# A change to a kernel

A Trainium2 kernel in raw Bass. Each change is traced through the code before it is run; then its result is given, and at the end why.

## The inputs

The reference program's inputs, by name, type and shape:

~~~text
L0_attn_x: float32 [4, 1024, 128]
L0_attn_Wq: float32 [128, 512]
L0_attn_Wkv: float32 [128, 1024]
L0_attn_Wout: float32 [512, 128]
L0_attn_lambda_q1: float32 [32]
L0_attn_lambda_k1: float32 [32]
L0_attn_lambda_q2: float32 [32]
L0_attn_lambda_k2: float32 [32]
L0_attn_gamma: float32 [64]
L0_ffn_sim_matrix: float32 [128, 16]
L0_ffn_gates: float32 [16]
L0_ffn_q_proj: float32 [16, 128, 64]
L0_ffn_k_proj: float32 [16, 128, 64]
L0_ffn_v_proj: float32 [16, 128, 64]
L0_ffn_o_proj: float32 [16, 64, 128]
~~~

## The kernel

This version passes the check below. Parts that the changes do not touch are left out, as marked.

~~~python
import math
from contextlib import ExitStack
import numpy as np
import concourse.bass as bass
from concourse import mybir
F32 = mybir.dt.float32
F16 = mybir.dt.float16
BF16 = mybir.dt.bfloat16
U32 = mybir.dt.uint32
ALU = mybir.AluOpType
ACT = mybir.ActivationFunctionType
AX = mybir.AxisListType
P = 128
B, T, C = 4, 1024, 128
NT = T // P
H, D = 8, 32
DV = 2 * D
G = H // 2
STEPS = B * G
UNITS = 16
ITERS = STEPS // 2
SLOTS = 2 * UNITS
HALF = T // 2
LAMBDA_INIT = 0.8 - 0.6 * math.exp(-0.3)
QSCALE = D ** -0.5
RMS_EPS = 1e-8
LN_EPS = 1e-5
SCALE_V = 640
TRANS_LAG = 3
RMS_AFTER = 5
PV_LAG = 11
PV_END = PV_LAG + NT - 1
COPY_LAG = PV_END
ROWS_LAG = COPY_LAG + 1
SQUARE_LAG = ROWS_LAG + 1
STAT_LAG = SQUARE_LAG + 1
NORM_LAG = STAT_LAG + 3
COLS_LAG = NORM_LAG + 1
PROJECT_LAG = COLS_LAG + 1
TAIL_SLOTS = PROJECT_LAG + 3
PROJ_SLOTS = {5: ("k0", 1), 6: ("k1", 1), 7: ("v1", 0), 13: ("q0", 2), 14: ("q1", 2), 15: ("v0", 1)}
PARTS = ("q0", "q1", "k0", "k1", "v0", "v1")
AHEAD = ("q0", "q1", "k0", "k1", "v0")
FIRST_SLOTS = {0: ("ln", 0), 1: ("ln", 1), 2: ("ln", 2), 3: ("q0", 1), 4: ("q1", 1), 8: ("ln", 3), 9: ("ln", 4), 10: ("ln", 5)}
E, DE = 16, 64
MASKED = -1e30
GATE_LEAST = 1e-12
WSCALE = 64.0
PART2_LAG = 4
EARLY = 3
POOL_BATCHES = (0, 1)
LN2_SLOT = SLOTS
BT = EARLY * NT
RSQ_SHIFT = 2.0 ** 30
RSQ_LEAST = 2.0 ** -64
SPLIT_PRODUCTS = ((0, 0), (0, 1), (1, 0))
def unit_of(s):
    j, u = divmod(s, UNITS)
    return j, j % 2, u // 8, (u // 4) % 2, u % 4, u % 8
def present(half, first, last):
    return not (first and half < 0) and not (last and half > 3)
def half_at(s, lag, first, last):
    half, rest = divmod(s - lag, 8)
    return half if rest == 0 and present(half, first, last) else None
def misc_fill(s, first, last):
    if first and s in FIRST_SLOTS:
        return FIRST_SLOTS[s]
    for stage, lag in (("rows", ROWS_LAG), ("cols", COLS_LAG), ("project", PROJECT_LAG)):
        if (s - lag) % 8 == 0:
            half = half_at(s, lag, first, last)
            return None if half is None else (stage, half)
    if s % UNITS not in PROJ_SLOTS or (first and s < 0):
        return None
    part, ahead = PROJ_SLOTS[s % UNITS]
    step = s // UNITS + ahead
    return None if last and step > 1 else (part, step)
def misc_fill_before(s, first, last):
    for r in range(s - 1, s - UNITS - 1, -1):
        if first and r < 0:
            return (AHEAD[-1], 0)
        if found := misc_fill(r, first, last):
            return found
def block_kernel(nc, x, wq, wkv, wout, lq1, lk1, lq2, lk2, gamma, sim, gates, eq, ek, ev, eo, out):
    ctx = ExitStack()
    with ctx:
        stack_of = {"memory": ctx}
        def sb(name, shape, dt=F32):
            return stack_of["memory"].enter_context(nc.sbuf_tensor(name, shape, dt))
        def ps(name, shape, dt=F32):
            return stack_of["memory"].enter_context(nc.psum_tensor(name, shape, dt))
        def sem(name):
            return ctx.enter_context(nc.semaphore(name))
        resid = sb("resid", [P, B * NT, C])
        xnT = sb("xnT", [P, B * T])
        wo_sb = sb("wo_sb", [P, G, C])
        gcol = sb("gcol", [P, 1])
        ident = sb("ident", [P, P])
        lam_in = sb("lam_in", [P, 4, D])
        lam_pr = sb("lam_pr", [P, 2, D])
        lam = sb("lam", [P, 6])
        stat = sb("stat", [P, 8, B * NT])
        simn = sb("simn", [P, E])
        simn_split = sb("simn_split", [P, 2, E], F16)
        sgate = sb("sgate", [P, E])
        small = sb("small", [P, 8, E])
        iota = sb("iota", [P, E])
        ones = sb("ones", [P, P])
        identb = sb("identb", [P, P], BF16)
        identh = sb("identh", [P, P], F16)
        causal = sb("causal", [P, P], BF16)
        prob1 = sb("prob1", [P, 4, T])
        prob2 = sb("prob2", [P, 4, T])
        x2c = prob2.rearrange("p b (t c) -> p (b t) c", c=C)
        x2sq = prob1
        x2n = xnT.rearrange("p (t c) -> p t c", c=C)
        gs = sb("gs", [P, 8, B * NT])
        part1 = ExitStack()
        stack_of["memory"] = part1
        xg = sb("xg", [P, 2, T])
        wg = sb("wg", [P, 2, 3, P])
        split = sb("split", [P, 4, T], F16)
        qa = sb("qa", [P, 2, 4, T], F16)
        ka = sb("ka", [P, 2, 4, T], F16)
        v_sb = sb("v_sb", [P, 2, NT, P])
        probT = sb("probT", [P, 2, NT, 2, HALF])
        negmax = sb("negmax", [P, 2, 2])
        sums = sb("sums", [P, 4, 2, 8])
        recip2 = sb("recip2", [P, 2])
        ccol = sb("ccol", [P, 4])
        attnT = sb("attnT", [P, HALF])
        attn_both = sb("attn_both", [P, 2, 4, 2, DV])
        attn, attn_sq = attn_both[:, 0, :, :, :], attn_both[:, 1, :, :, :]
        rms_const = sb("rms_const", [P, 2])
        attn_n = sb("attn_n", [P, 4, 2, DV])
        attn_nT = sb("attn_nT", [P, 4, P])
        tl = sb("tl", [P, 12, 8])
        xn_last = attn_both[:, :, :, :, :].rearrange("p n t h d -> p (n t h d)")
        xc_all = probT[:, 0, :, :, :].rearrange("p a b c -> p (a b c)")[:, 0:B * T]
        xn_all = probT[:, 1, :, :, :].rearrange("p a b c -> p (a b c)")[:, 0:B * T]
        xc, xn, xsq = ([f(b) for b in range(B)] for f in (
            lambda b: xc_all[:, b * T:(b + 1) * T], lambda b: xn_all[:, b * T:(b + 1) * T] if b < B - 1 else xn_last, lambda b: prob1[:, b, :]))
        score_ps = ps("score_ps", [P, 2, T])
        trans_ps = ps("trans_ps", [P, 2, 512])
        attn_ps = ps("attn_ps", [P, HALF])
        misc_ps = ps("misc_ps", [P, 512])
        ahead_ps = [score_ps[:, n // 2, n % 2 * HALF:(n % 2 + 1) * HALF] for n in range(4)] + [misc_ps[:, :]]
        part1.close()
        stack_of["memory"] = ctx
        ew = sb("ew", [P, E, 3 * DE])
        eow = sb("eow", [P, E // 2, C])
        x2T = sb("x2T", [P, 2, 2, T], F16)
        gl = sb("gl", [P, 10, B * NT, E])
        top8 = sb("top8", [P, B * NT, 8])
        top8i = sb("top8i", [P, B * NT, 8], U32)
        top2f = sb("top2f", [P, B * NT, 2])
        rw_all = sb("rw_all", [P, B * NT, E])
        xs = sb("xs", [P, 2, E, C])
        ew_split = sb("ew_split", [P, 2, E, 3 * DE], F16)
        eow_split = sb("eow_split", [P, 2, E // 2, C], F16)
        xsT = sb("xsT", [P, 2, 2, E, P], F16)
        kv2 = sb("kv2", [P, NT, 2 * DE])
        kv_first = sb("kv_first", [P, 2 * DE])
        qs = sb("qs", [P, 2, 3, P], F16)
        qkT = sb("qkT", [P, 3, T], F16)
        p2 = sb("p2", [P, 2, T])
        p2T = sb("p2T", [P, NT, P])
        nm2 = sb("nm2", [P, 2])
        sum2 = sb("sum2", [P, 2])
        rec2 = sb("rec2", [P, 2])
        mx = sb("mx", [P, 2, E, DE])
        mxT = sb("mxT", [P, 2, E // 2, P], F16)
        yo = sb("yo", [P, 2, C])
        t_ps = ps("t_ps", [P, 2, 512])
        s2_ps = ps("s2_ps", [P, T])
        qkv_ps = ps("qkv_ps", [P, 512])
        qk_ps = ps("qk_ps", [P, 1024], F16)
        o2_ps = ps("o2_ps", [P, 512])
        y_ps = ps("y_ps", [P, 512])
        x_in, const_in = [sem(f"x_in{b}") for b in range(B)], sem("const_in")
        ident_ok, lam_ok, wo_ok, lam_chain, lam_exp = (sem(n) for n in ("ident_ok", "lam_ok", "wo_ok", "lam_chain", "lam_exp"))
        ln_v, ln_sq, ln_y, ln_T, ln_A, ln_V, ln_late = (sem(n) for n in ("ln_v", "ln_sq", "ln_y", "ln_T", "ln_A", "ln_V", "ln_late"))
        ln_mean_v, ln_mean, ln_centred, ln_scale, ln_normed = (sem(n) for n in ("ln_mean_v", "ln_mean", "ln_centred", "ln_scale", "ln_normed"))
        first_weights, first_stacked = sem("first_weights"), sem("first_stacked")
        step_in = (sem("step_in_even"), sem("step_in_odd"))
        stacked = {"q": sem("q_stacked"), "k": sem("k_stacked")}
        filled = {part: sem("filled_" + part) for part in PARTS}
        high_ok = {"q": sem("q_high_ok"), "k": sem("k_high_ok")}
        low_ok = {"q": sem("q_low_ok"), "k": sem("k_low_ok")}
        v_ok, scaled_P, scaled_V = sem("v_ok"), sem("scaled_P"), sem("scaled_V")
        score_ok, max_ok, exp_ok, rec_ok, c_ok, mix_ok = (sem(n) for n in ("score_ok", "max_ok", "exp_ok", "rec_ok", "c_ok", "mix_ok"))
        trans_ok, pv_ok, attnT_ok = (sem(n) for n in ("trans_ok", "pv_ok", "attnT_ok"))
        probT_ok = (sem("probT_ok_0"), sem("probT_ok_1"))
        rows_ok, attn_copied, stat_ok, rms_v, norm_v = (sem(n) for n in ("rows_ok", "attn_copied", "stat_ok", "rms_v", "norm_v"))
        cols_ok, attn_nT_ok, out_ok, resid_ok = (sem(n) for n in ("cols_ok", "attn_nT_ok", "out_ok", "resid_ok"))
        rms_const_ok = sem("rms_const_ok")
        experts_in = sem("experts_in")
        const2_in, iota_ok, mask_ok = sem("const2_in"), sem("iota_ok"), sem("mask_ok")
        g_top, w_scaled, w_hi, w_lo = sem("g_top"), sem("w_scaled"), sem("w_hi"), sem("w_lo")
        c2_v, c2_a, c2_p = sem("c2_v"), sem("c2_a"), sem("c2_p")
        g_sum, g_mean, g_cP, g_cV, g_sq, g_ss, g_y, g_scale, g_nP, g_nV, g_T, g_A, g_V, g_lg, g_v, g_exp, rw_ok = (
            sem("g_" + n) for n in ("sum", "mean", "centred_P", "centred_V", "sq", "ss", "y", "scale", "normed_P",
                                    "normed_V", "T", "A", "V", "lg", "v", "exp", "rw"))
        (xs_ok, xT_ps, xT_hi, xT_lo, qkv_ok, hi2, lo2, kv_read, kv_first_ok, qkt_ps, qkt_ok, s2_ok, max2, exp2, pT_ps,
         pT_A, pT_V, pv2, rec2_ok, mx_ok, mT_ps, mT_hi, mT_lo, y_ok, y_done) = (sem("p2_" + n) for n in (
            "xs", "xT_ps", "xT_hi", "xT_lo", "qkv", "hi", "lo", "kv_read", "kv_first", "qkt_ps", "qkt", "s", "max", "exp",
            "pT_ps", "pT_A", "pT_V", "pv", "rec", "mx", "mT_ps", "mT_hi", "mT_lo", "y", "y_done"))
        stored = [sem("stored0"), sem("stored1")]
        LNV = 18
        C2V = 12
        GLATE, GNORM, GEXP = 6, 13, 25
        def gate_ps(n, half):
            return (t_ps[:, half, :], s2_ps[:, half * 512:(half + 1) * 512])[n % 2]
        def misc_free(eng, s, it, first, last):
            kind, which = misc_fill_before(s, first, last)
            if kind in PARTS:
                read(eng, kind, 2 * it + which)
            elif kind == "ln":
                eng.wait_ge(ln_late, which + 1)
            elif kind == "rows":
                eng.wait_ge(attn_copied, 2 * (4 * it + which) + 1)
            elif kind == "cols":
                eng.wait_ge(attn_nT_ok, 4 * it + which + 1)
            else:
                eng.wait_ge(resid_ok, 4 * it + which + 1)
        def read(eng, part, j):
            eng.wait_ge(v_ok if part[0] == "v" else low_ok[part[0]], 2 * j + int(part[1]) + 1)
        block = ctx.enter_context(nc.Block())
        @block.sync
        def _(sp):
            def weights(par, column0, done):
                for n, w in enumerate((wq[:, bass.ds(column0, P)], wkv[:, bass.ds(column0, P)],
                                       wkv[:, bass.ds(column0 + H * DV, P)])):
                    sp.dma_start(wg[:, par, n, :], w).then_inc(done, 16)
            sp.dma_start(simn[:, :], sim).then_inc(const2_in, 16)
            sp.dma_start(sgate[:, :], gates.rearrange("(a e) -> a e", a=1).to_broadcast([P, E])).then_inc(const2_in, 16)
            for b in range(B):
                sp.dma_start(resid[:, b * NT:(b + 1) * NT, :],
                             x[b].rearrange("(t p) c -> p t c", p=P)).then_inc(x_in[b], 16)
                if b == 0:
                    weights(0, 0, first_weights)
            weights(1, P, first_weights)
# ... lines 242 to 247 left out
            def load_step(par, token0, column0):
                weights(par, column0, step_in[par])
                sp.dma_start(xg[:, par, :], xnT[:, bass.ds(token0, T)]).then_inc(step_in[par], 16)
            def stack_rows(kind, par, subs, done):
                dst, base, order = {"q": (qa, 0, (0, 0, 1, 1)), "k": (ka, 2, (0, 1, 0, 1))}[kind]
                for sub in subs:
                    for row, part in enumerate(order):
                        sp.dma_start(dst[D * row:D * row + D, par, sub, :],
                                     split[D * sub:D * sub + D, base + part, :]).then_inc(done, 16)
            def stack(kind, par, j, scored=None):
                halves, tiles = 2 * (j + 1), None if scored is None else 2 * scored
                sp.wait_ge(low_ok[kind], halves)
                if scored is not None:
                    sp.wait_ge(score_ok, tiles)
                stack_rows(kind, par, range(4), stacked[kind])
# ... lines 263 to 270 left out
            def two_steps(it, first, last):
                for k in range(2):
                    j = 2 * it + k
                    if not last:
                        token0, column0 = (j + 2) // G * T, (j + 2) % G * P
                        sp.wait_ge(filled["v1"], j + 1)
                        load_step(k, token0, column0)
                    if not (last and k == 1):
                        stack("k", (k + 1) % 2, j + 1, None if first and k == 0 else UNITS * j)
                    if not last:
                        stack("q", k, j + 2, UNITS * (j + 1))
# ... lines 282 to 292 left out
            def store(tile, r):
                sp.wait_ge(y_done, tile + 1)
                sp.dma_start(out_rows[:, bass.ds(tile, 1), :], yo[:, r:r + 1, :]).then_inc(stored[r], 16)
# ... lines 296 to 322 left out
            def tokens(ap):
                return ap.unsqueeze(2).to_broadcast([P, NT, C])
            def tiles(ap):
                return ap.rearrange("p (t c) -> p t c", t=NT)
# ... lines 327 to 335 left out
            def mix(n, u):
                pool.wait_ge(c_ok, n + 1)
                pool.tensor_tensor(prob2[:, u, SCALE_V:T], prob2[:, u, SCALE_V:T],
                                   ccol[:, u:u + 1].to_broadcast([P, T - SCALE_V]), ALU.mult).then_inc(scaled_P, 1)
                pool.wait_ge(scaled_P, n + 1)
                pool.wait_ge(scaled_V, n + 1)
                pool.tensor_tensor(prob1[:, u, :], prob1[:, u, :], prob2[:, u, :], ALU.add).then_inc(mix_ok, 1)
            def rms(h):
                pool.wait_ge(stat_ok, 2 * (h + 1))
                pool.tensor_tensor(tl[:, 2, :], tl[:, 1, :], tl[:, 1, :], ALU.mult).then_inc(rms_v, 1)
                pool.wait_ge(rms_v, 4 * h + 1)
                pool.tensor_tensor(tl[:, 3, :], tl[:, 2, :], tl[:, 0, :], ALU.mult).then_inc(rms_v, 1)
                pool.wait_ge(rms_v, 4 * h + 2)
                pool.tensor_tensor(tl[:, 4, :], tl[:, 3, :], rms_const[:, 0:1].to_broadcast([P, 8]), ALU.pow).then_inc(rms_v, 1)
                pool.wait_ge(rms_v, 4 * h + 3)
                pool.tensor_tensor(tl[:, 5, :], tl[:, 4, :], rms_const[:, 1:2].to_broadcast([P, 8]), ALU.add).then_inc(rms_v, 1)
            def units(h, tail):
                for u in range(8):
                    mix(8 * h + u, u % 4)
                    if tail and u == RMS_AFTER:
                        rms(h - 2)
# ... lines 357 to 379 left out
            def scale_by_experts(m, r, peeled):
                if not peeled:
                    pool.wait_ge(xT_ps, 4 * (m - 1))
                pool.tensor_tensor(xs[:, r, :, :], x2n[:, bass.ds(m, 1), :].to_broadcast([P, E, C]),
                                   rw_all[:, bass.ds(m, 1), :].rearrange("p a e -> p e a").to_broadcast([P, E, C]),
                                   ALU.mult).then_inc(xs_ok, 1)
# ... lines 386 to 391 left out
        def _(pe):
# ... lines 393 to 401 left out
            def proj_fill(part, into, x, par):
                half = int(part[1])
                if part[0] != "v":
                    mm = pe.matmul(into, wg[:, par, "qk".index(part[0]), :],
                                   x[:, half * HALF:(half + 1) * HALF], start=True, stop=True)
                else:
                    for t in range(4):
                        tile = half * 4 + t
                        mm = pe.matmul(into[:, t * P:(t + 1) * P], x[:, tile * P:(tile + 1) * P],
                                       wg[:, par, 2, :], start=True, stop=True)
                mm.then_inc(filled[part], 1)
# ... lines 413 to 417 left out
            def scores(n, s, sub, peeled):
                j, par, half, head, qt, _ = unit_of(s)
                if not (peeled and n < 1):
                    pe.wait_ge(exp_ok, 2 * n - 1 + sub)
                q0 = (half * 4 + qt) * P
                for kh in range(2):
                    mm = pe.matmul(score_ps[:, sub, kh * HALF:(kh + 1) * HALF],
                                   qa[:, par, head * 2 + sub, q0:q0 + P],
                                   ka[:, par, head * 2 + sub, kh * HALF:(kh + 1) * HALF], start=True, stop=True)
                mm.then_inc(score_ok, 1)
            def slots(it, first, last):
# ... lines 429 to 432 left out
                for s in range(end):
# ... lines 434 to 437 left out
                    if not (first and u < 0) and not (last and u >= SLOTS):
                        pe.wait_ge(mix_ok, n - TRANS_LAG + 1)
                        for kb in range(2):
                            if not (first and u == 0):
                                pe.wait_ge(probT_ok[kb], n - TRANS_LAG)
                            for t in range(4):
                                k0 = (kb * 4 + t) * P
                                mm = pe.transpose(trans_ps[:, kb, t * P:(t + 1) * P], prob1[:, u % 4, k0:k0 + P], ident[:, :])
                            mm.then_inc(trans_ok, 1)
                    half, kt = divmod(s - PV_LAG, 8)
                    def values(head):
                        return pe.matmul(attn_ps[head * DV:(head + 1) * DV, :],
                                         v_sb[:, (half // 2) % 2, kt, head * DV:(head + 1) * DV],
                                         probT[:, half % 2, kt, head, :], start=kt == 0, stop=kt == 7)
# ... lines 452 to 509 left out
            def gate_logits(n):
                pe.wait_ge(g_V, 2 * (n + 1))
                if n == 0:
                    pe.wait_ge(c2_v, C2V)
                for t in range(NT):
                    for k, (x_part, w_part) in enumerate(SPLIT_PRODUCTS):
                        mm = pe.matmul(qkv_ps[:, (n * NT + t) * E:(n * NT + t + 1) * E], x2T[:, n % 2, x_part, t * P:(t + 1) * P],
                                       simn_split[:, w_part, :], start=k == 0, stop=k == 2)
                mm.then_inc(g_lg, 1)
# ... lines 519 to 532 left out
            def tiles2(it, first, last):
                for t in range(NT + PART2_LAG if last else NT):
                    m = NT * it + t
                    def live(lag):
                        return not (first and t < lag) and not (last and t - lag >= NT)
# ... lines 538 to 550 left out
                    def x_transposes(group, bank):
                        if not live(0):
                            return
                        if group == 0:
                            pe.wait_ge(xs_ok, m + 1)
                        bank_read(bank, ("y of m - 1", "x1 of m - 1") if group < 2 else ("p", "x0"))
                        for e in range(4):
                            mm = pe.transpose(t_ps[:, bank, e * P:(e + 1) * P], xs[:, t % 2, 4 * group + e, :], ident[:, :])
                        mm.then_inc(xT_ps, 1)
# ... lines 560 to 586 left out
                    def m_transposes(bank):
                        if not live(3):
                            return
                        v = (t - 3) % NT
                        if bank == 0:
                            pe.wait_ge(mx_ok, m - 2)
                        bank_read(bank, ("x1", "p", "y of m - 1"))
                        for g in range(4):
                            e = 8 * bank + 2 * g
                            mm = pe.transpose(t_ps[:, bank, g * P:(g + 1) * P],
                                              mx[:, v % 2, e:e + 2, :].rearrange("p e d -> p (e d)"), ident[:, :])
                        mm.then_inc(mT_ps, 1)
# ... lines 599 to 621 left out
                    if live(1):
# ... lines 623 to 626 left out
                        keys = (v + 1) * P
                        for k0 in range(0, keys, 512):
                            k1 = min(k0 + 512, keys)
                            diag = k1 == keys
                            pe.matmul(s2_ps[:, k0:k1], qkT[:, 0, v * P:(v + 1) * P], qkT[:, 1, k0:k1], start=True, stop=False)
                            mm = pe.matmul(s2_ps[:, k0:k1], qkT[:, 0, v * P:(v + 1) * P], qkT[:, 2, k0:k1], start=False, stop=not diag)
                            if diag:
                                mm = pe.matmul(s2_ps[:, k1 - P:k1], identb[:, :], causal[:, :], start=False, stop=True)
                        mm.then_inc(s2_ok, 1)
                    experts(1)
# ... lines 637 to 660 left out
            def copy_probT(s, n, it, bank, first, last):
                v = s - TRANS_LAG
                if (first and v < 0) or (last and v >= SLOTS):
                    return
                half, u = v // 8, v % 8
                if u == 0 and not (first and half < 2):
                    act.wait_ge(pv_ok, 8 * (4 * it + half - 1))
                act.wait_ge(trans_ok, 2 * (n - TRANS_LAG) + bank + 1)
                act.activation(probT[:, half % 2, 4 * bank:4 * bank + 4, u // 4, (u % 4) * P:(u % 4 + 1) * P],
                               trans_ps[:, bank, :].rearrange("p (k q) -> p k q", k=4), ACT.Copy).then_inc(probT_ok[bank], 1)
            def rsqrt_seed(y, l, v, ready, n, done_sem, k):
                act.wait_ge(ready, n)
                act.activation(l, v, ACT.Ln).then_inc(done_sem, 1)
                act.wait_ge(done_sem, k + 1)
                act.activation(y, l, ACT.Exp, scale=-0.5).then_inc(done_sem, 1)
# ... lines 676 to 710 left out
            def ln2_squares(b):
                act.wait_ge(*((g_cP, b + 1) if b in POOL_BATCHES else (g_cV, b - 1)))
                if b == 0:
                    act.wait_ge(trans_ok, 2 * STEPS * UNITS)
                act.activation(x2sq[:, b, :], x2c[:, b * NT:(b + 1) * NT, :].rearrange("p t c -> p (t c)"),
                               ACT.Square).then_inc(g_sq, 1)
# ... lines 717 to 720 left out
                    def softmax(sub):
                        act.wait_ge(max_ok, 2 * n + sub + 1)
                        if sub == 0 and not (first and s < 4):
                            act.wait_ge(trans_ok, 2 * (n - 3))
                        if sub == 1 and not (first and s < 4):
                            act.wait_ge(mix_ok, n - 3)
                        act.activation(prob2[:, s % 4, :] if sub else prob1[:, s % 4, :], score_ps[:, sub, :], ACT.Exp,
                                       bias=negmax[:, s % 2, sub:sub + 1],
                                       accum_out=sums[:, s // 8, sub, s % 8:s % 8 + 1]).then_inc(exp_ok, 1)
# ... lines 730 to 769 left out
            def empty_gate(n):
                if n >= 2:
                    act.wait_ge(g_lg, n - 1)
                for half in range(2):
                    act.wait_ge(g_T, 2 * n + half + 1)
                    act.activation(x2T[:, n % 2, 0, half * HALF:(half + 1) * HALF], gate_ps(n, half), ACT.Copy).then_inc(g_A, 1)
# ... lines 776 to 793 left out
                    def live(lag):
                        return not (first and t < lag) and not (last and t - lag >= NT)
                    def x_copy(group):
                        if not live(0):
                            return
                        act.wait_ge(xT_ps, 4 * m + group + 1)
                        if group == 0 and not (first and t < 2):
                            act.wait_ge(qkv_ok, m - 1)
                        act.activation(xsT[:, t % 2, 0, 4 * group:4 * group + 4, :],
                                       t_ps[:, group % 2, :].rearrange("p (e q) -> p e q", e=4), ACT.Copy).then_inc(xT_hi, 1)
# ... lines 804 to 860 left out
        def _(dve):
            def newton(y, v, t, u, sm, base):
                dve.tensor_tensor(t, v, y, ALU.mult).then_inc(sm, 1)
                dve.wait_ge(sm, base + 1)
                dve.tensor_tensor(u, t, y, ALU.mult).then_inc(sm, 1)
                dve.wait_ge(sm, base + 2)
                dve.tensor_scalar(u, u, -0.5, 1.5, ALU.mult, ALU.add).then_inc(sm, 1)
                dve.wait_ge(sm, base + 3)
            def tiles(ap):
                return ap.rearrange("p (t c) -> p t c", t=NT)
            def tokens(ap):
                return ap.unsqueeze(2).to_broadcast([P, NT, C])
            links = {}
            def link(ins, sm):
                links[sm.name] = links.get(sm.name, 0) + 1
                ins.then_inc(sm, 1)
                dve.wait_ge(sm, links[sm.name])
            def polished(y, v, t, u, sm):
                link(dve.tensor_tensor(t, v, y, ALU.mult), sm)
                link(dve.tensor_tensor(t, t, y, ALU.mult), sm)
                link(dve.tensor_scalar(t, t, -0.5, 1.5, ALU.mult, ALU.add), sm)
                link(dve.tensor_tensor(u, t, y, ALU.mult), sm)
# ... lines 883 to 896 left out
            def batch_sums(b):
                dve.wait_ge(x_in[b], 16)
                return dve.tensor_reduce(stat[:, 0, b * NT:(b + 1) * NT], resid[:, b * NT:(b + 1) * NT, :], AX.X, ALU.add)
# ... lines 900 to 920 left out
            def proj_low(part, j, src):
                kind, half = part[0], int(part[1])
                dve.wait_ge(high_ok[kind], 2 * j + half + 1)
                cols = slice(half * HALF, (half + 1) * HALF)
                row = 2 * "qk".index(kind)
                dve.scalar_tensor_tensor(out=split[:, row + 1, cols], in0=src,
                                         scalar=QSCALE if kind == "q" else 1.0, in1=split[:, row, cols],
                                         op0=ALU.mult, op1=ALU.subtract).then_inc(low_ok[kind], 1)
# ... lines 929 to 950 left out
            def rows(x, b):
                return x[:, b * NT:(b + 1) * NT, :]
            def per_tile(k, b):
                return gs[:, k, b * NT:(b + 1) * NT]
            def ln2_sum(b):
                dve.tensor_reduce(per_tile(0, b), rows(resid, b), AX.X, ALU.add).then_inc(g_sum, 1)
            def ln2_centre(b):
                dve.tensor_tensor(rows(x2c, b), rows(resid, b), tokens(per_tile(1, b)), ALU.add).then_inc(g_cV, 1)
            def ln2_square_sums(b):
                dve.wait_ge(g_sq, b + 1)
                dve.tensor_reduce(per_tile(7, b), tiles(x2sq[:, b, :]), AX.X, ALU.add).then_inc(g_ss, 1)
            def ln2_scale(b):
                dve.tensor_tensor(rows(x2n, b), rows(x2c, b), tokens(per_tile(0, b)), ALU.mult).then_inc(g_nV, 1)
# ... lines 964 to 991 left out
                    def row_max(n, s, sub):
                        dve.wait_ge(score_ok, 2 * n + sub + 1)
                        dve.tensor_reduce(negmax[:, s % 2, sub:sub + 1], score_ps[:, sub, :], AX.X, ALU.max,
                                          negate=True).then_inc(max_ok, 1)
# ... lines 996 to 1053 left out
            def empty_gate(n):
                for half in range(2):
                    dve.wait_ge(g_A, 2 * n + half + 1)
                    cols = slice(half * HALF, (half + 1) * HALF)
                    dve.tensor_tensor(x2T[:, n % 2, 1, cols], gate_ps(n, half), x2T[:, n % 2, 0, cols],
                                      ALU.subtract).then_inc(g_V, 1)
# ... lines 1060 to 1084 left out
            NTB = B * NT
            def per_token(ap):
                return ap.unsqueeze(2).to_broadcast([P, NTB, E])
            def per_expert(ap):
                return ap.unsqueeze(1).to_broadcast([P, NTB, E])
# ... lines 1090 to 1122 left out
                    def live(lag):
                        return not (first and t < lag) and not (last and t - lag >= NT)
                    def x_copy(group):
                        if not live(0):
                            return
                        dve.wait_ge(xT_hi, 4 * m + group + 1)
                        dve.tensor_tensor(xsT[:, t % 2, 1, 4 * group:4 * group + 4, :],
                                          t_ps[:, group % 2, :].rearrange("p (e q) -> p e q", e=4),
                                          xsT[:, t % 2, 0, 4 * group:4 * group + 4, :], ALU.subtract).then_inc(xT_lo, 1)
# ... lines 1132 to 1187 left out
_INS = ["L0_attn_x", "L0_attn_Wq", "L0_attn_Wkv", "L0_attn_Wout", "L0_attn_lambda_q1", "L0_attn_lambda_k1",
        "L0_attn_lambda_q2", "L0_attn_lambda_k2", "L0_attn_gamma", "L0_ffn_sim_matrix", "L0_ffn_gates",
        "L0_ffn_q_proj", "L0_ffn_k_proj", "L0_ffn_v_proj", "L0_ffn_o_proj"]
def kernel(**inputs):
# ... lines 1192 to 1195 left out
    for name in _INS:
        a = np.ascontiguousarray(inputs[name])
        arrays[f"in_{name}"] = a
        args.append(nc.dram_tensor(f"in_{name}", a.shape, mybir.dt.from_np(a.dtype), kind="ExternalInput").ap())
    out = nc.dram_tensor("out_0", (B, T, C), F32, kind="ExternalOutput").ap()
# ... lines 1201 to 1204 left out
~~~

## The check

Each version is built for the chip and then run in the instruction-level simulator with its race detector on. The run must end, and the outputs must be finite and agree with the reference within bounds. A version can fail by a data race, a semaphore race, a deadlock, NaN or inf, wrong values, a read of memory that it has not written, or a refusal by the build. The simulator fills memory that was never written with NaN and refuses most reads of bytes that still belong to an earlier tile.

## Change 1, to the kernel above

~~~diff
--- before.py
+++ after.py
@@ -38,7 +38,7 @@
 COLS_LAG = NORM_LAG + 1
 PROJECT_LAG = COLS_LAG + 1
 TAIL_SLOTS = PROJECT_LAG + 3
-PROJ_SLOTS = {5: ("k0", 1), 6: ("k1", 1), 7: ("v1", 0), 13: ("q0", 2), 14: ("q1", 2), 15: ("v0", 1)}
+PROJ_SLOTS = {5: ("v1", 0), 6: ("k0", 1), 7: ("k1", 1), 13: ("v0", 1), 14: ("q0", 2), 15: ("q1", 2)}
 PARTS = ("q0", "q1", "k0", "k1", "v0", "v1")
 AHEAD = ("q0", "q1", "k0", "k1", "v0")
 FIRST_SLOTS = {0: ("ln", 0), 1: ("ln", 1), 2: ("ln", 2), 3: ("q0", 1), 4: ("q1", 1), 8: ("ln", 3), 9: ("ln", 4), 10: ("ln", 5)}
~~~

### Trace

1. The one hunk rewrites `PROJ_SLOTS`. Within each trio the v part moves to the front: v1 goes from 7 to 5, k0 from 5 to 6, k1 from 6 to 7, v0 from 15 to 13, q0 from 13 to 14, q1 from 14 to 15. The "ahead" numbers stay. Touched are the order of fills in `misc_ps` and the timing of `filled`, `v_ok`, `low_ok`, `stacked`, `wg`, `xg`, `split`, `v_sb`. No new instruction, shape or operand appears.

2. Slot clashes. `ROWS_LAG`=19, `COLS_LAG`=25 and `PROJECT_LAG`=26 give residues 3, 1, 2 mod 8. `FIRST_SLOTS` holds 0 to 4 and 8 to 10. The new keys are the same set {5,6,7,13,14,15}, so nothing is shadowed and no fill is lost.

3. When does each projection of step J run? q0, q1 in step J-2 at 14, 15; k0, k1 in J-1 at 6, 7; v0 in J-1 at 13; v1 in J at 5. The order q, k, v0, v1 per step is what it was. For J=0 everything up to v0 is in `AHEAD`, and v1 comes at slot 5.

4. Can the reload overwrite operands still in use? `sp.wait_ge(filled["v1"], j + 1)` guards `load_step(k, ...)`, which writes `wg` and `xg` of parity j%2. Users of step j are its six fills, and v1(j) is still last. The Trainium skill (TensorE) says matmuls complete in program order, so v1's increment covers the others. The next user of that parity is q0(j+2), at slot 14 of step j, nine slots later; its `step_in` wait is in left-out lines of slots, and q0 is still the first fill of a loaded step.

5. Does the xnT source exist for that load? j=2 loads step 4, batch 1, after v1(2) at slot 37. The late LN fills end at slot 10 of step 0, and PE passes `misc_free` after each of them. The two-slot shift leaves that far behind.

6. `misc_ps` reuse. `misc_fill_before` searches the same table, so it adapts.
   - First trip: s=5 finds q1(1), wait low_ok q 4; s=6 finds v1(0), wait v_ok 2; s=7 finds k0(1), low_ok k 3; s=8 (ln 3) finds k1(1), low_ok k 4.
   - Middle trip: s=1 walks to r=-1, giving ("q1", -1+2=1), wait low_ok q 2*(2it+1)+2. The previous trip's slot 31 filled step 2(it-1)+1+2 = 2it+1, the same one.
   - Last trip: s=14 and s=15 give step 2, None. s=17 walks back to 13, ("v0",1), v_ok 2*(2it+1)+1. s=21 is v1 of step 1; 22, 23, 29, 30, 31 give None. Every wait names a fill that exists.

7. Is `v_ok` still monotone? Order v0(0), v1(0) at 5, v0(1) at 13, v1(1) at 21: counts 1, 2, 3, 4, as `2 * j + int(part[1]) + 1` expects. low_ok k and q see 0 then 1 of each step likewise.

8. `v_sb` written too early? v0(j+1) now comes at 16j+13 into parity (j+1)%2. Its old reader is step j-1, whose second half has `PV_LAG` slots 16j+3 to 16j+10. PE issued those matmuls before the fill, and in-order completion makes `filled["v0"]` cover them. v1(j) at 16j+5 replaces step j-2 data, last read at 16(j-1)+10. The margin at v0 shrinks from five slots to three and stays positive.

9. Is v data ready? PV of half 2j needs tile 0 at 16j+11 and tile 4 at 16j+15. v0(j) is at 16(j-1)+13 and v1(j) at 16j+5, both earlier than before.

10. Do k or q arrive too late, making a cycle? k1(j+1) at slot 7 feeds `stack("k", ...)`, which needs low_ok k 2(j+2) and scores of step j-1; its consumer is scores of step j+1 from slot 16. SP first waits for v1(j), now at slot 5, ahead of k. q1(j+2) at slot 15 feeds the q stack, which waits for score_ok 32(j+1), reached by step j's own scores; q is used a step later. None of these waits needs a later fill.

11. `split` reuse: k0(j+1) overwrites rows stacked for step j, and that stack sits earlier in SP's order; the copy's wait is in left-out proj_copy. The shift by one slot is later, not earlier, for k and q.

12. v fills now share slots 5 and 13 with the `STAT_LAG` work (21 mod 8 = 5). Printed waits of rms use `stat_ok` only, so the shared slot likely adds no loop. The interleaving itself lies in the left-out part of slots.

13. Weighing: no fault follows from the printed lines. The riskiest new access is the v0(j+1) copy into `v_sb` at slot 13, closed by PE order behind PV at slot 10 through `mm.then_inc(filled[part], 1)`. The expectation is a pass, with residual doubt for slot-specific code in the left-out parts.

Verdict before the run: it passes the check (chance of passing: 87 in 100).

### Result

The version passed the check.

## Why change 1 passed

A near version deadlocked:

~~~text
DeadlockException: Deadlock detected!
simulate(): machine quiescent with 22 timeline(s) still parked — deadlock:
  core 0 I-130: parked on SemWait { wait: SyncWait { sync_type: semaphore, id: 137, ant_name: Some("k_low_ok"), wait_mode: sem_ge_imm, wait_value: Some(4), wait_reg: None }, receive_overhead_ns: 0 }
  core 0 I-515: parked on SemWait { wait: SyncWait { sync_type: semaphore, id: 140, ant_name: Some("scaled_V"), wait_mode: sem_ge_reg, wait_value: None, wait_reg: Some("Pool_tmp_509") }, receive_overhead_ns: 35 }
[cut]
~~~

From that version to this one:

~~~diff
--- before.py
+++ after.py
@@ -39,5 +39,5 @@
 PROJECT_LAG = COLS_LAG + 1
 TAIL_SLOTS = PROJECT_LAG + 3
-PROJ_SLOTS = {0: ("k0", 1), 5: ("v1", 0), 6: ("k1", 1), 8: ("q0", 2), 13: ("v0", 1), 14: ("q1", 2)}
+PROJ_SLOTS = {5: ("v1", 0), 6: ("k0", 1), 7: ("k1", 1), 13: ("v0", 1), 14: ("q0", 2), 15: ("q1", 2)}
 PARTS = ("q0", "q1", "k0", "k1", "v0", "v1")
 AHEAD = ("q0", "q1", "k0", "k1", "v0")
~~~

The rule that decides the case comes from the code. In the first trip, `if first and s in FIRST_SLOTS` returns before `PROJ_SLOTS` is read, so any projection keyed 0 to 4 or 8 to 10 is lost at those slots of step 0. This version's keys are 5, 6, 7, 13, 14 and 15. They miss those slots, and they also miss the residues 3, 1 and 2 mod 8 of rows, cols and project.

The near version put `("k0", 1)` at 0 and `("q0", 2)` at 8. In its first trip, slots 0 and 8 return `("ln", 0)` and `("ln", 3)`, so k0 of step 1 is never projected. SP's first `stack("k", 1, 1, None)` waits for `low_ok["k"]` at 2 * (1 + 1) = 4. With k0(0), k1(0) and k1(1), at most three increments come. The message shows exactly `k_low_ok` parked at 4. The Pool wait on `scaled_V` is likely downstream.

Here k0(1) and k1(1) run at slots 6 and 7, which brings the count to 4.

The reordering itself keeps v1 last of a step's six fills, so `sp.wait_ge(filled["v1"], j + 1)` still guards the reload of `wg` and `xg`. v0(j+1) is issued at slot 16j+13, after the last PV of step j-1 at 16j+10.

On a chip. No chip run of this version is shown, and a pass in the simulator leaves that open.

The trace in hindsight. The forecast was right. Step 2 decided it: "nothing is shadowed and no fill is lost" is the property that the near version breaks, and step 6 counts `low_ok` k to 4. Step 3's "q0, q1 in step J-2 at 14, 15" fails for J=1, whose q fills sit at slots 3 and 4 of step 0; step 6 uses the right slot. Step 12's "Printed waits of rms use `stat_ok` only" is false: rms also waits on `rms_v` at 4h+1, 4h+2 and 4h+3. Steps 4, 5, 11 and 12 rested partly on left-out lines: the `step_in` wait, the calls of `misc_free`, the copy's wait and the slot code. For the simulated run, the pass settles the doubts about those places.

To carry over. When entries of a slot table move, check each new key in the first trip against every table and lag consulted before it, then count the increments of the first wait that needs the moved fill.
